# A change to a kernel

A Trainium2 kernel in raw Bass. Each change is traced through the code before it is run; then its result is given, and at the end why.

## The inputs

From the reference program:

~~~python
kernel_name = 'mk_xattn_ffn_d4_seqx_r8_612d60'
~~~

The reference program's inputs, by name, type and shape:

~~~text
x: float32 [8, 128, 128]
ctx_1024: float32 [8, 128, 128]
L0_xattn_wq_w: float32 [128, 128]
L0_xattn_wq_b: float32 [128]
L0_xattn_wk_w: float32 [128, 128]
L0_xattn_wk_b: float32 [128]
L0_xattn_wv_w: float32 [128, 128]
L0_xattn_wv_b: float32 [128]
L0_xattn_wo_w: float32 [128, 128]
L0_xattn_wo_b: float32 [128]
L0_ffn_Wg: float32 [128, 8]
L0_ffn_gamma: float32 [8, 128]
L0_ffn_beta: float32 [8, 128]
L0_ffn_W1: float32 [8, 128, 512]
L0_ffn_b1: float32 [8, 512]
L0_ffn_W2: float32 [8, 512, 128]
L0_ffn_b2: float32 [8, 128]
L1_xattn_Wk: float32 [128, 128]
L1_xattn_bk: float32 [128]
L1_xattn_Wv: float32 [128, 128]
L1_xattn_bv: float32 [128]
L1_xattn_Wq: float32 [16, 128, 128]
L1_xattn_bq: float32 [16, 128]
L1_xattn_Wo: float32 [2048, 128]
L1_xattn_bo: float32 [128]
L1_xattn_Wg: float32 [128, 512]
L1_xattn_bg: float32 [512]
L1_xattn_Wl: float32 [128, 512]
L1_xattn_bl: float32 [512]
L1_xattn_Wm: float32 [512, 128]
L1_xattn_bm: float32 [128]
L1_xattn_g1: float32 [128]
L1_xattn_b1: float32 [128]
L1_xattn_g2: float32 [128]
L1_xattn_b2: float32 [128]
L1_ffn_Wg: float32 [128, 16]
L1_ffn_bg: float32 [16]
L1_ffn_bias: float32 [16]
L1_ffn_W1: float32 [16, 128, 256]
L1_ffn_b1: float32 [16, 256]
L1_ffn_W2: float32 [16, 256, 128]
L1_ffn_b2: float32 [16, 128]
L2_xattn_Wq: float32 [128, 128]
L2_xattn_bq: float32 [128]
L2_xattn_Wk: float32 [128, 128]
L2_xattn_bk: float32 [128]
L2_xattn_Wv: float32 [128, 128]
L2_xattn_bv: float32 [128]
L2_xattn_Wo: float32 [128, 128]
L2_xattn_bo: float32 [128]
L2_ffn_router_w: float32 [8, 128]
L2_ffn_w_gate: float32 [8, 128, 512]
L2_ffn_w_up: float32 [8, 128, 512]
L2_ffn_w_down: float32 [8, 512, 128]
L3_xattn_w_sim: float32 [384]
L3_xattn_b_sim: float32 [1]
L3_xattn_W_qv: float32 [512, 128]
L3_xattn_b_qv: float32 [128]
L3_ffn_router_w: float32 [8, 128]
L3_ffn_router_b: float32 [8]
L3_ffn_w1: float32 [8, 128, 512]
L3_ffn_b1: float32 [8, 512]
L3_ffn_w2: float32 [8, 512, 128]
L3_ffn_b2: float32 [8, 128]
L3_ffn_gamma: float32 [128]
L3_ffn_beta: float32 [128]
~~~

## The kernel

This version passes the check below. Parts that the changes do not touch are left out, as marked.

~~~python
import concourse.bass as bass
from concourse import mybir
from contextlib import ExitStack
NB, P, D = 8, 128, 128
T = NB * P
H = 16
DH = D // H
E0, F0 = 8, 512
E1, F1 = 16, 256
E2, F2 = 8, 512
F3 = 512
FM = 512
# ... lines 13 to 22 left out
_place(COLS, [("bq0", 1), ("bk0", 1), ("gamma0", E0), ("beta0", E0 + 1), ("b1_0", E0 * F0 // P),
              ("bk1", 1), ("bq1", H), ("bg1", FM // P), ("bl1", FM // P), ("b1_1", E1 * F1 // P),
              ("bq2", 1), ("bk2", 1), ("w1s", 1), ("w2s", 1), ("w3s", 1), ("b1_3", F3 // P)])
_place(ROWS, [("bv0", D), ("bo0", D), ("bv1", D), ("bo1", D), ("bm1", D), ("g1", D), ("be1", D),
              ("g2", D), ("be2", D), ("bv2", D), ("bo2", D), ("b2_3", D), ("g3", D), ("be3", D),
              ("bqv", D), ("rbg", E1), ("rbias", E1), ("bsim", 1)])
_place(SQS, [("wq0", D), ("wk0", D), ("wv0", D), ("wo0", D), ("r0", E0), ("wk1", D), ("wv1", D),
             ("r1", E1), ("wq2", D), ("wk2", D), ("wv2", D), ("wo2", D), ("r2", E2), ("wqv", 4 * D)])
# ... lines 31 to 37 left out
def pipelined(eng, order, groups, iterations, close):
    for stage, n, back in stages(order, groups, True, False):
        stage(0, n)
    close()
    with eng.Fori(1, iterations) as it:
        for stage, n, back in stages(order, groups, True, True):
            stage(it - back, n)
        close()
    for stage, n, back in stages(order, groups, False, True):
        stage(iterations - 1, n)
    close()
class Steps:
    def __init__(self, eng, sem):
        self.eng, self.sem, self.n = eng, sem, 0
    def one(self):
        self.n += 1
        return 1
    def close(self):
# ... lines 56 to 59 left out
def build(nc, x_in, ctx_in, ctxT_in, cols_in, rows_in, sq_in, w0_in, w1q_in, w1o_in, w1m_in, w1_in,
# ... lines 61 to 68 left out
    with ctx:
        def sb(name, shape, dt=F32):
            return ctx.enter_context(nc.sbuf_tensor(name, shape, dt))
        def sem(name):
            return ctx.enter_context(nc.semaphore(name))
        x = sb("x_tok", [P, NB, D])
        xn = sb("xn_tok", [P, NB, D])
        xnT = sb("xn_feat", [D, T])
        ctxT = sb("ctx_feat", [D, T])
        kT = sb("keys_feat", [D, T])
        qT = sb("queries_feat", [D, T])
        iv = sb("values_ctx", [P, NB, D])
        mv = sb("values_state", [P, NB, D])
        xm = iv
        ctx_tok = mv
        att = sb("att_tok", [P, NB, D])
        attT = sb("att_feat", [D, T])
        prob = sb("probabilities", [P, 2, H, P])
        probT = sb("probabilities_keys", [P, 2, H, P])
        scratch = sb("scratch", [P, 10, 512])
        def part(at, **sizes):
# ... lines 90 to 96 left out
        v_wide = part(2, t=32)
        v_kept = part(4, t=32)
        qh = part(0, t=P)
        qmk = part(2, t=P)
        mva = part(4, t=D)
        heads = part(6, t=D)
        headsT = part(8, t=P)
        hT = sb("hidden", [P, 2, 4, 512])
        normed = sb("expert_input", [D, 2, T])
# ... lines 106 to 118 left out
        ident = sb("identity", [P, P])
# ... lines 120 to 150 left out
        batt = probT[0:NB, 1, 8, :]
        batt2 = probT[0:NB, 1, 9, :]
        bstat = sb("row_weights_stats", [NB, 4])
        batt_col = sb("row_weights", [P, NB])
        hc_bar = sb("hc_bar", [D, NB])
        def col(name, i=0, n=1):
            at = COLS[name][0] + i
            return cols[:, bass.ds(at, n)] if not isinstance(at, int) else cols[:, at:at + n]
# ... lines 159 to 161 left out
        def row_b(name):
            return row(name)[:, None, :].broadcast_to([P, NB, D])
        def w(name, i=0, n=None):
            at, size = SQS[name]
            return sq[:, at + i:at + i + (n or size)]
        bank = [ctx.enter_context(nc.psum_tensor(f"bank{i}", [P, 512], F32)) for i in range(8)]
        def b4(i):
            return bank[i][:, :].rearrange("p (a b) -> p a b", a=4)
# ... lines 170 to 183 left out
        dve_steps = sem("dve_steps")
# ... lines 185 to 194 left out
        qkv_ready_pool = sem("qkv_ready_pool")
        qk_ready = sem("qk_ready")
        qk_free = sem("qk_free")
        scores_done = sem("scores_done")
        neg_max_ready = sem("neg_max_ready")
        probs_ready = sem("probs_ready")
        probsT_done = sem("probsT_done")
# ... lines 202 to 209 stand in the diff
        keptT_done = sem("keptT_done")
        v_kept_ready = sem("v_kept_ready")
        att_ready = sem("att_ready")
        exps_done = sem("exps_done")
        scores_free = sem("scores_free")
        inverse_ready = sem("inverse_ready")
        turn_free = sem("turn_free")
# ... lines 217 to 249 left out
        w_in_free = [sem("w_in_free0"), sem("w_in_free1")]
        w_out_free = [sem("w_out_free0"), sem("w_out_free1")]
        y_done = sem("y_done")
        y_free = sem("y_free")
        result_ready = sem("result_ready")
        store_done = sem("store_done")
        x3_sim = sem("x3_sim")
# ... lines 257 to 267 stand in the diff
        x3_bexp = sem("x3_bexp")
        x3_b = sem("x3_b")
        x3_bT = sem("x3_bT")
        x3_bTe = sem("x3_bTe")
        x3_hc = sem("x3_hc")
        x3_feats = sem("x3_feats")
        x3_out = sem("x3_out")
# ... lines 275 to 279 left out
        class FFN:
# ... lines 281 to 283 left out
            def w1(self, part, sub, fc):
                return part[:, sub, fc * P:(fc + 1) * P]
            def up(self, part, sub, fc):
                at = self.FC * P + fc * P
                return part[:, sub, at:at + P]
# ... lines 289 to 303 left out
        def halves(eng, order, f, close, between={}, before_last=None):
# ... lines 305 to 310 left out
            close()
            if iterations > 1:
                with eng.Fori(1, iterations) as i:
                    for stage, n, back in stages(order, groups, True, True):
                        stage(i - back, n)
                    close()
# ... lines 317 to 320 left out
            close()
        @block.sync
        def _(sp):
# ... lines 324 to 328 left out
            sp.dma_start(rows[:, :], rows_in.broadcast_to([P, ROWS["end"]])).then_inc(rows_loaded, 16)
# ... lines 330 to 353 left out
            sp.dma_start(ctx_tok[:, :, :], ctx_in).then_inc(ctx_tok_loaded, 16)
            load_experts(w2_in, ffn2)
            load_weights(w3_in, ffn3, 0)
            for half in range(2):
                sp.wait_ge(result_ready, 1)
                sp.sem_inc(result_ready, -1)
                four = slice(4 * half, 4 * half + 4)
                sp.dma_start(out[:, four, :], x[:, four, :]).then_inc(store_done, 16)
            sp.wait_ge(store_done, 32)
        @block.gpsimd
        def _(pool):
            st = Steps(pool, pool_steps)
            pool.memset(ident[:, :], 0.0).then_inc(st.sem, st.one())
# ... lines 367 to 373 left out
            pool.affine_select(out=ident[:, :], in_=ident[:, :], compare_op=ALU.not_equal,
# ... lines 375 to 394 left out
            st.close()
            def inverse_roots(halves=(0, 1)):
                for half in halves:
                    four = slice(4 * half, 4 * half + 4)
                    pool.wait_ge(var_ready, 1)
                    pool.sem_inc(var_ready, -1)
                    pool.tensor_tensor(rstd[:, four], var_eps[:, four], neg_half[:, four], ALU.pow)\
                        .then_inc(rstd_ready, 1)
            def narrow_attention():
                pool.wait_ge(qkv_ready_pool, 1)
                pool.sem_inc(qkv_ready_pool, -1)
                def spread_queries_keys(it, n):
# ... lines 407 to 409 left out
                    for masked, keys in ((k_mask_hi, in_hi), (k_mask_lo, in_lo)):
                        pool.tensor_tensor(masked[:, n // 4, :, :],
                                           keys[:, 0, tok][:, None, :].broadcast_to([D, 4, P]),
                                           head_mask[:, :, None].broadcast_to([D, 4, P]), ALU.mult)\
# ... lines 414 to 423 left out
                def spread_values(it, n):
                    pool.wait_ge(v_free, 1)
                    pool.sem_inc(v_free, -1)
                    four = [P, 4, 4, 32]
                    v_b = iv[:, bass.ds(2 * it + n // 4, 1), :].rearrange("p b (j c) -> p (b j) c", j=4)
                    pool.tensor_tensor(v_wide[:, n // 4, :, :].rearrange("p (j i) c -> p j i c", j=4),
                                       v_b[:, :, None, :].broadcast_to(four),
                                       slot_mask[:, None, :, :].broadcast_to(four), ALU.mult)\
                        .then_inc(v_ready, 1)
                def normalise(it, n):
                    pool.wait_ge(inverse_ready, 1)
                    pool.sem_inc(inverse_ready, -1)
                    h = slice(4 * (n % 4), 4 * (n % 4) + 4)
                    pool.tensor_tensor(prob[:, n // 4, h, :], prob[:, n // 4, h, :],
                                       r[:, n // 4, h][:, :, None].broadcast_to([P, 4, P]), ALU.mult)\
# ... lines 439 to 442 left out
                pipelined(pool, [(spread_queries_keys, (0, 4), 0), (spread_values, (0, 4), 5),
                                 (normalise, range(8), 5)], 8, NB // 2, st.close)
# ... lines 445 to 448 left out
            def split_weights(f, sub):
                n = slice(0, f.in_columns())
# ... lines 451 to 454 left out
                pool.tensor_scalar(w_hi[:, sub, n], w_in[:, n], 1.0, None, ALU.mult)\
# ... lines 456 to 462 left out
                st.close()
# ... lines 464 to 510 left out
        def _(act):
            st = Steps(act, act_steps)
            def evacuate_transposed(dst, also=(), split=False):
                for half in range(2):
# ... lines 515 to 517 left out
                    act.activation(dst[:, tokens], bank[half][:, :], ACT.Copy).then_inc(st.sem, st.one())
# ... lines 519 to 554 left out
            def wide_attention():
# ... lines 556 to 560 left out
                def copy_headsT(it, n):
                    act.wait_ge(headsT_done, 1)
                    act.sem_inc(headsT_done, -1)
                    act.activation(headsT[:, n % 2, :, :], b4(5), ACT.Copy).then_inc(headsT_ready, 1)
# ... lines 565 to 613 left out
            for g in range(2):
# ... lines 615 to 622 left out
                act.sem_inc(x3_exp, 1)
# ... lines 624 to 632 left out
        def _(pe):
            def mm(o, l, rh, start=True, stop=True, **kw):
                return pe.matmul(o, l, rh, start=start, stop=stop, **kw)
# ... lines 636 to 736 left out
            def wide_attention():
                def queries(it, n):
                    pe.wait_ge(q_free, 1)
                    pe.sem_inc(q_free, -1)
                    for i in range(4):
                        m = mm(b4(0)[:, i, :], wq1[:, 4 * (n % 4) + i, :],
                               xnT[:, bass.ds((2 * it + n // 4) * P, P)])
                    m.then_inc(heads_q_done, 1)
                def scores(it, n):
                    pe.wait_ge(qh_ready, 1)
                    pe.sem_inc(qh_ready, -1)
                    for i in range(4):
                        mm(b4(1 + n % 2)[:, i, :], qh[:, n % 2, i, :],
                           kT[:, bass.ds((2 * it + n // 4) * P, P)])
# ... lines 751 to 754 left out
                    for i in range(4):
                        at = 4 * (n % 2) + i
                        m = mm(bank[7][:, at:at + 1], qmk[:, n % 2, i, :], ones[:, :])
                    m.then_inc(scores_done, 1)
                def turn(it, n):
                    pe.wait_ge(probs_ready, 1)
                    pe.sem_inc(probs_ready, -1)
                    for i in range(4):
                        t = pe.transpose(b4(3)[:, i, :], prob[:, 0, 4 * (n % 2) + i, :], ident[:, :])
                    t.then_inc(probsT_done, 1)
                def values(it, n):
                    pe.wait_ge(probsT_ready, 1)
                    pe.sem_inc(probsT_ready, -1)
                    for i in range(4):
                        m = mm(b4(4)[:, i, :], probT[:, 0, 4 * (n % 2) + i, :],
                               iv[:, bass.ds(2 * it + n // 4, 1), :].rearrange("p a b -> p (a b)"))
                    m.then_inc(pv_done, 1)
                def turn_heads(it, n):
                    pe.wait_ge(heads_ready, 1)
                    pe.sem_inc(heads_ready, -1)
                    for i in range(4):
                        t = pe.transpose(b4(5)[:, i, :], heads[:, n % 2, i, :], ident[:, :])
                    t.then_inc(headsT_done, 1)
                def output(it, n):
# ... lines 779 to 783 left out
                    for i in range(4):
                        h = 4 * (n % 4) + i
                        m = mm(bank[6][:, 0:D], headsT[:, n % 2, i, :], wo1[:, h, :],
# ... lines 787 to 792 left out
                pipelined(pe, [(queries, range(8), 0), (scores, range(8), 1), (output, range(8), 5),
# ... lines 794 to 801 left out
            def route(weight, experts, src):
                for b in range(NB):
                    m = mm(bank[7][:, b * experts:(b + 1) * experts], src[:, b * P:(b + 1) * P], weight)
                m.then_inc(router_done, 1)
            def turn_weights(experts):
                pe.wait_ge(cw_ready, 1)
                pe.sem_inc(cw_ready, -1)
                for b in range(NB):
                    t = pe.transpose(b4(6 + b // 4)[0:experts, b % 4, :], cw[:, b, 0:experts], ident[:, :])
                t.then_inc(cwT_done, 1)
            def bias_products(b2, experts):
# ... lines 813 to 815 left out
                for b in range(NB):
                    m = mm(b4(6 + b // 4)[:, b % 4, :], cwT[0:experts, b * P:(b + 1) * P], b2[0:experts, :])
# ... lines 818 to 820 left out
            def ffn(f, b2=None):
                def hidden(i, n):
# ... lines 823 to 831 left out
                    tokens = slice(half * 512, (half + 1) * 512)
                    for fc in range(f.FC):
# ... lines 834 to 838 left out
                        m = split_products(bank[at_bank][:, :],
                                           lambda part: f.w1((w_lo, w_hi)[part], sub, fc),
                                           lambda part: (in_lo, in_hi)[part][:, at, tokens], True, True)
                        if f.gated:
                            m = split_products(bank[3 + at_bank][:, :],
                                               lambda part: f.up((w_lo, w_hi)[part], sub, fc),
                                               lambda part: (in_lo, in_hi)[part][:, at, tokens],
                                               True, True)
                        m.then_inc(h_done, 1)
                def output(i, n):
# ... lines 849 to 856 left out
                    for t in range(4):
                        tokens = slice(t * P, (t + 1) * P)
                        for fc in range(f.FC):
                            m = mm(b4(f.output_bank(n))[:, t, :], hT[:, half, fc, tokens], f.w2(sub, fc),
# ... lines 861 to 878 left out
            project(w("wq0"), xnT, 6)
# ... lines 880 to 886 left out
            route(w("r0"), E0, xnT)
# ... lines 888 to 899 left out
            project(w("wk1"), xnT, 2)
            project_tok(w("wv1"), xnT, 4)
# ... lines 902 to 905 left out
            transpose_tiles(iv, norm_tok_ready)
# ... lines 907 to 912 left out
            route(w("r1"), E1, xnT)
# ... lines 914 to 919 left out
            project(w("wq2"), xnT, 6)
            pe.wait_ge(qkv_ready, 1)
            pe.sem_inc(qkv_ready, -1)
            narrow_attention(True)
            attention_output(w("wo2"))
            transpose_tiles(xn, norm_tok_ready)
            pe.wait_ge(feat_ready, 1)
            pe.sem_inc(feat_ready, -1)
            route(w("r2"), E2, xnT)
            ffn(ffn2)
# ... lines 930 to 968 stand in the diff
                m = mm(bank[2][:, 16 + b:17 + b], xn[:, b, :], batt_col[:, b:b + 1])
# ... lines 970 to 981 stand in the diff
            ffn(ffn3)
        @block.vector
        def _(dve):
            st = Steps(dve, dve_steps)
            def norm_stats(half, src, eps):
                batches = range(4 * half, 4 * half + 4)
                four = slice(4 * half, 4 * half + 4)
                dve.wait_ge(st.sem, st.n)
                for b in batches:
                    dve.bn_stats(stats[:, b, :], src[:, b, :]).then_inc(st.sem, st.one())
                dve.wait_ge(st.sem, st.n)
                for b in batches:
                    dve.bn_aggr(mean_var[:, b, :], stats[:, b, :]).then_inc(st.sem, st.one())
                dve.wait_ge(st.sem, st.n)
                dve.tensor_scalar(var_eps[:, four], mean_var[:, four, 1], eps, None, ALU.add)\
                    .then_inc(st.sem, st.one())
                dve.wait_ge(st.sem, st.n)
                dve.sem_inc(var_ready, 1)
            def norm_apply(half, src, dst, give=None, gamma=None, shift=None):
                batches = range(4 * half, 4 * half + 4)
                if gamma:
                    for b in batches:
                        dve.scalar_tensor_tensor(src[:, b, :], src[:, b, :], mean_var[:, b, 0:1],
                                                 row(gamma), ALU.subtract, ALU.mult)\
# ... lines 1006 to 1009 left out
                for b in batches:
                    if gamma:
                        dve.scalar_tensor_tensor(dst[:, b, :], src[:, b, :], rstd[:, b:b + 1], shift(b),
                                                 ALU.mult, ALU.add).then_inc(st.sem, st.one())
                    else:
                        dve.tensor_scalar(dst[:, b, :], src[:, b, :], mean_var[:, b, 0:1], rstd[:, b:b + 1],
                                          ALU.subtract, ALU.mult).then_inc(st.sem, st.one())
# ... lines 1017 to 1019 left out
            def norm_half(half, src, dst, eps, *args):
                norm_stats(half, src, eps)
                norm_apply(half, src, dst, *args)
            def norm_x():
                for half in range(2):
                    norm_stats(half, x, 1e-5)
# ... lines 1026 to 1029 left out
            def add_row_to_x(name):
                dve.tensor_tensor(x[:, :, :], x[:, :, :], row_b(name), ALU.add).then_inc(st.sem, st.one())
                dve.wait_ge(st.sem, st.n)
            def x_of(b):
                return x[:, b, :]
            def copy_projected(dst, at, bias, scale):
                for half in range(2):
                    dve.wait_ge(projected, 1)
                    dve.sem_inc(projected, -1)
                    dve.tensor_scalar(dst[:, half * 512:(half + 1) * 512], bank[at + half][:, :],
                                      col(bias), scale, ALU.add, ALU.mult).then_inc(st.sem, st.one())
            def split_keys():
                dve.wait_ge(st.sem, st.n)
                dve.tensor_copy(in_hi[:, 0, :], kT[:, :]).then_inc(st.sem, st.one())
                dve.wait_ge(st.sem, st.n)
                dve.tensor_tensor(in_lo[:, 0, :], kT[:, :], in_hi[:, 0, :], ALU.subtract)\
                    .then_inc(st.sem, st.one())
            def copy_values(dst, at, bias):
                for half in range(2):
                    dve.wait_ge(projected, 1)
                    dve.sem_inc(projected, -1)
                    dve.tensor_tensor(dst[:, 4 * half:4 * half + 4, :], b4(at + half),
                                      row(bias)[:, None, :].broadcast_to([P, 4, D]), ALU.add)\
                        .then_inc(st.sem, st.one())
            def narrow_attention(prune):
                def maxima(it, n):
# ... lines 1056 to 1059 left out
                    dve.tensor_reduce(neg_max[:, n, :], b4(n % 2), X_AX, ALU.max, negate=True)\
                        .then_inc(neg_max_ready, 1)
                def inverse_sums(it, n):
                    dve.wait_ge(exps_done, 1)
                    dve.sem_inc(exps_done, -1)
                    h = slice(4 * (n % 4), 4 * (n % 4) + 4)
                    dve.reciprocal(r[:, n // 4, h], z[:, n // 4, h]).then_inc(st.sem, st.one())
                    dve.wait_ge(st.sem, st.n)
                    dve.sem_inc(inverse_ready, 1)
                def copy_probsT(it, n):
# ... lines 1070 to 1072 left out
                    dve.tensor_copy(probT[:, n // 4, h:h + 4, :], b4(2 + n % 2)).then_inc(st.sem, st.one())
# ... lines 1074 to 1076 left out
                def copy_out(it, n):
# ... lines 1078 to 1081 left out
                    dve.tensor_copy(attT[:, bass.ds((2 * it + n // 4) * P, P)], bank[6 + n // 4][:, 0:P])\
# ... lines 1083 to 1085 left out
                def column_sums(it, n):
                    dve.wait_ge(probsT_copied, 1)
                    dve.sem_inc(probsT_copied, -1)
                    h = slice(4 * (n % 4), 4 * (n % 4) + 4)
                    dve.tensor_reduce(col_sum[:, n // 4, h], probT[:, n // 4, h, :], X_AX, ALU.add)\
# ... lines 1091 to 1094 left out
                def rank(it, n):
                    dve.wait_ge(ranked_done, 1)
                    dve.sem_inc(ranked_done, -1)
                    dve.tensor_scalar(ranked[:, 0:P], bank[5][0:H, P - 1::-1][:, 0:P], -1.0, None,
                                      ALU.mult).then_inc(st.sem, st.one())
# ... lines 1100 to 1117 left out
                def keep_values(it, n):
# ... lines 1119 to 1122 left out
                    dve.tensor_tensor(v_kept[:, n // 4, :, :], v_wide[:, n // 4, :, :],
                                      bank[5][:, 256:256 + H][:, :, None].broadcast_to([P, H, 32]), ALU.mult)\
# ... lines 1125 to 1128 left out
                if prune:
                    order = [(maxima, range(8), 0), (inverse_sums, range(8), 1), (rank, (3, 7), 5),
                             (keep_values, (3, 7), 6), (column_sums, range(8), 4), (copy_out, (3, 7), 8)]
                else:
                    order = [(maxima, range(8), 0), (inverse_sums, range(8), 1), (copy_out, (3, 7), 5),
                             (copy_probsT, range(8), 3)]
                st.close()
                pipelined(dve, order, 8, NB // 2, st.close)
                dve.sem_inc(att_ready, 1)
            def attention_output(bias):
                dve.tensor_tensor(x[:, :, :], x[:, :, :], row_b(bias), ALU.add).then_inc(st.sem, st.one())
                dve.wait_ge(st.sem, st.n)
                for half in range(2):
                    dve.wait_ge(y_attn_done, 1)
                    dve.sem_inc(y_attn_done, -1)
                    part = x[:, 4 * half:4 * half + 4, :]
                    dve.tensor_tensor(part, part, b4(2 + half), ALU.add).then_inc(st.sem, st.one())
                    norm_stats(half, x, 1e-5)
            def mlp_norm(half):
                norm_half(half, att, xm, 1e-6, norm_tok_ready, "g1", lambda b: row("be1"))
            def wide_attention():
                def queries(it, n):
# ... lines 1151 to 1153 left out
                    dve.tensor_tensor(qh[:, n % 2, :, :], b4(0),
                                      cols[:, at:at + 4][:, :, None].broadcast_to([P, 4, P]), ALU.add)\
# ... lines 1156 to 1160 left out
                def maxima(it, n):
                    dve.wait_ge(scores_done, 1)
                    dve.sem_inc(scores_done, -1)
                    own = bank[7][:, 4 * (n % 2):4 * (n % 2) + 4]
                    m = row_max[:, n % 2, :]
                    dve.tensor_reduce(m, b4(1 + n % 2), X_AX, ALU.max).then_inc(st.sem, st.one())
# ... lines 1167 to 1169 left out
                    dve.tensor_scalar(neg_max[:, n, :], m, -SC1, None, ALU.mult).then_inc(st.sem, st.one())
                    dve.wait_ge(st.sem, st.n)
                    dve.scalar_tensor_tensor(self_arg[:, n % 2, :], own, SC1, neg_max[:, n, :],
                                             ALU.mult, ALU.add).then_inc(st.sem, st.one())
# ... lines 1174 to 1176 left out
                def weights(it, n):
                    dve.wait_ge(probs_ready_dve, 1)
                    dve.sem_inc(probs_ready_dve, -1)
                    four = slice(4 * (n % 2), 4 * (n % 2) + 4)
                    total, inv = z[:, 1, four], r[:, 0, 4 * (n % 4):4 * (n % 4) + 4]
                    dve.tensor_tensor(total, z[:, 0, four], self_exp[:, n % 2, :], ALU.add)\
                        .then_inc(st.sem, st.one())
                    dve.wait_ge(st.sem, st.n)
                    dve.reciprocal(inv, total).then_inc(st.sem, st.one())
                    dve.wait_ge(st.sem, st.n)
                    dve.tensor_tensor(self_w[:, n % 2, :], self_exp[:, n % 2, :], inv, ALU.mult)\
# ... lines 1188 to 1190 left out
                def heads_out(it, n):
# ... lines 1192 to 1195 left out
                    for i in range(4):
                        dve.scalar_tensor_tensor(heads[:, n % 2, i, :], b4(4)[:, i, :],
                                                 r[:, 0, 4 * (n % 4) + i:4 * (n % 4) + i + 1],
                                                 mva[:, n % 2, i, :], ALU.mult, ALU.add)\
# ... lines 1200 to 1202 left out
                def residual(it, n):
                    if isinstance(it, int) and (it, n) == (NB // 2 - 1, 7):
                        mlp_norm(0)
                    dve.wait_ge(wo_done, 1)
                    dve.sem_inc(wo_done, -1)
                    b = bass.ds(2 * it + n // 4, 1)
                    dve.tensor_tensor(att[:, b, :], xn[:, b, :], bank[6][:, 0:D][:, None, :], ALU.add)\
                        .then_inc(st.sem, st.one())
# ... lines 1211 to 1218 stand in the diff
                lg = logits[:, :, 0:experts]
                dve.tensor_copy(lg, bank[7][:, 0:NB * experts].rearrange("p (b e) -> p b e", b=NB))\
                    .then_inc(st.sem, st.one())
                for bias in biases:
                    dve.wait_ge(st.sem, st.n)
                    dve.tensor_tensor(lg, lg, row(bias)[:, None, :].broadcast_to([P, NB, experts]), ALU.add)\
                        .then_inc(st.sem, st.one())
# ... lines 1226 to 1240 left out
                dve.tensor_scalar(w_a[:, :], gap_exp[:, :], 1.0, None, ALU.add).then_inc(st.sem, st.one())
                dve.wait_ge(st.sem, st.n)
                dve.reciprocal(w_a[:, :], w_a[:, :]).then_inc(st.sem, st.one())
                dve.wait_ge(st.sem, st.n)
                dve.tensor_tensor(w_b[:, :], w_a[:, :], gap_exp[:, :], ALU.mult).then_inc(st.sem, st.one())
                full = [P, NB, experts]
                number = expert_no[:, 0:experts][:, None, :].broadcast_to(full)
                for o, i, weight in ((cw, 0, w_a), (cw_b, 1, w_b)):
                    dve.wait_ge(st.sem, st.n)
                    dve.tensor_tensor(o[:, :, 0:experts], number,
                                      best_no[:, :, i:i + 1].broadcast_to(full), ALU.is_equal)\
                        .then_inc(st.sem, st.one())
                    dve.wait_ge(st.sem, st.n)
                    dve.tensor_tensor(o[:, :, 0:experts], o[:, :, 0:experts],
                                      weight[:, :, None].broadcast_to(full), ALU.mult)\
                        .then_inc(st.sem, st.one())
                dve.wait_ge(st.sem, st.n)
                dve.tensor_tensor(cw[:, :, 0:experts], cw[:, :, 0:experts], cw_b[:, :, 0:experts], ALU.add)\
# ... lines 1259 to 1262 left out
            def copy_weights(experts):
                dve.wait_ge(cwT_done, 1)
                dve.sem_inc(cwT_done, -1)
                for half in range(2):
                    dve.tensor_copy(cwT[0:experts, half * 512:(half + 1) * 512],
                                    bank[6 + half][0:experts, :]).then_inc(st.sem, st.one())
                dve.wait_ge(st.sem, st.n)
                dve.sem_inc(cwT_ready, 1)
            def add_biases():
                dve.wait_ge(bias_done, 1)
                dve.sem_inc(bias_done, -1)
                for half in range(2):
                    part = x[:, 4 * half:4 * half + 4, :]
                    dve.tensor_tensor(part, part, b4(6 + half), ALU.add).then_inc(st.sem, st.one())
                dve.wait_ge(st.sem, st.n)
                dve.sem_inc(bias_free, 1)
            def split_input():
                for half in range(2):
                    tokens = slice(half * 512, (half + 1) * 512)
                    dve.wait_ge(input_hi_ready, 1)
                    dve.sem_inc(input_hi_ready, -1)
                    dve.tensor_tensor(in_lo[:, 0, tokens], xnT[:, tokens], in_hi[:, 0, tokens],
                                      ALU.subtract).then_inc(input_ready, 1)
            def scaled_input(e, sub):
                for half in range(2):
                    tokens = slice(half * 512, (half + 1) * 512)
                    for part in (in_hi, normed):
                        dve.tensor_scalar(part[:, sub, tokens], kT[:, tokens], col("gamma0", e),
                                          col("beta0", e), ALU.mult, ALU.add).then_inc(st.sem, st.one())
                    dve.wait_ge(st.sem, st.n)
                    dve.tensor_tensor(in_lo[:, sub, tokens], normed[:, sub, tokens],
                                      in_hi[:, sub, tokens], ALU.subtract).then_inc(input_ready, 1)
            def ffn(f, finish, between={}, before_last=None):
                def gate(i, n):
                    half = n % 2
                    for fc in range(f.FC):
                        dve.wait_ge(g_done, 1)
                        dve.sem_inc(g_done, -1)
                        h, up = hT[:, half, fc, :], bank[3 + f.hidden_bank(n, fc)][:, :]
                        if f.up_bias:
                            dve.scalar_tensor_tensor(h, up, col(f.up_bias, fc), h, ALU.add, ALU.mult)\
                                .then_inc(h_ready, 1)
                        else:
                            dve.tensor_tensor(h, up, h, ALU.mult).then_inc(h_ready, 1)
                def next_input(i, n):
                    scaled_input(2 * i + n // 2 + 1, 1 - n // 2)
                def output(i, n):
# ... lines 1310 to 1313 left out
                    finish(2 * i + n // 2, n, b4(f.output_bank(n)))
# ... lines 1315 to 1321 left out
                st.close()
                halves(dve, order, f, st.close, between, before_last)
            def combine(e, n, ps):
                for t in range(4):
                    b = 4 * (n % 2) + t
                    dve.scalar_tensor_tensor(x[:, b, :], ps[:, t, :], cw[:, b, bass.ds(e, 1)],
                                             x[:, b, :], ALU.mult, ALU.add).then_inc(st.sem, st.one())
            def residual_into(dst):
                def finish(e, n, ps):
                    part = dst[:, 4 * n:4 * n + 4, :]
                    dve.tensor_tensor(part, part, ps, ALU.add).then_inc(st.sem, st.one())
# ... lines 1333 to 1339 left out
            copy_projected(kT, 2, "bk0", 1.0)
            copy_values(iv, 4, "bv0")
# ... lines 1342 to 1350 left out
            for half in range(2):
                norm_apply(half, x, xn, norm_tok_ready)
                norm_stats(half, xn, 1e-6)
# ... lines 1354 to 1358 left out
            def weights0():
                route(E0, [], give=[cw_ready])
                dve.tensor_tensor(cw_sum[:, :], w_a[:, :], w_b[:, :], ALU.add).then_inc(st.sem, st.one())
                dve.wait_ge(st.sem, st.n)
                for b in range(NB):
                    dve.scalar_tensor_tensor(x[:, b, :], xn[:, b, :], cw_sum[:, b:b + 1], x[:, b, :],
                                             ALU.mult, ALU.add).then_inc(st.sem, st.one())
# ... lines 1366 to 1370 left out
            copy_projected(kT, 2, "bk1", 1.0)
            copy_values(iv, 4, "bv1")
# ... lines 1373 to 1377 left out
            dve.tensor_tensor(xn[:, :, :], xn[:, :, :], row_b("bo1"), ALU.add).then_inc(st.sem, st.one())
# ... lines 1379 to 1383 left out
            add_row_to_x("be2")
            dve.tensor_tensor(mv[:, :, :], xm[:, :, :], row_b("bm1"), ALU.add).then_inc(st.sem, st.one())
# ... lines 1386 to 1395 left out
            copy_projected(kT, 2, "bk2", 1.0)
            copy_values(iv, 4, "bv2")
# ... lines 1398 to 1400 left out
            copy_projected(qT, 6, "bq2", SC0)
            dve.wait_ge(st.sem, st.n)
            dve.sem_inc(qkv_ready, 1)
            dve.sem_inc(qkv_ready_pool, 1)
            narrow_attention(True)
            attention_output("bo2")
            for half in range(2):
# ... lines 1408 to 1413 stand in the diff
            dve.tensor_scalar(qT[:, :], xnT[:, :], col("w3s"), col("w2s"), ALU.mult, ALU.add)\
# ... lines 1415 to 1420 stand in the diff
                four = slice(4 * g, 4 * g + 4)
                dve.tensor_reduce(m_sim[:, four], b4(g), X_AX, ALU.max).then_inc(st.sem, st.one())
                dve.wait_ge(st.sem, st.n)
                dve.tensor_scalar(neg_max[:, g, :], m_sim[:, four], -1.0, None, ALU.mult)\
# ... lines 1425 to 1430 stand in the diff
            dve.tensor_scalar(m_sim[:, :], m_sim[:, :], row("bsim"), None, ALU.add)\
                .then_inc(st.sem, st.one())
            dve.wait_ge(st.sem, st.n)
            dve.sem_inc(x3_m, 1)
            dve.wait_ge(x3_mT, 1)
            dve.sem_inc(x3_mT, -1)
            dve.tensor_copy(batt[:, :], bank[3][0:NB, 0:P]).then_inc(st.sem, st.one())
            dve.wait_ge(st.sem, st.n)
            dve.tensor_reduce(bstat[:, 0:1], batt[:, :], X_AX, ALU.max, negate=True)\
                .then_inc(st.sem, st.one())
# ... lines 1441 to 1446 stand in the diff
                dve.wait_ge(st.sem, st.n)
                dve.sem_inc(x3_te, 1)
            dve.wait_ge(x3_bexp, 1)
            dve.sem_inc(x3_bexp, -1)
            dve.reciprocal(bstat[:, 2:3], bstat[:, 1:2]).then_inc(st.sem, st.one())
# ... lines 1452 to 1479 stand in the diff
            dve.wait_ge(st.sem, st.n)
            dve.tensor_tensor(normed[:, 0, :], xnT[:, :], kT[:, :], ALU.mult).then_inc(st.sem, st.one())
            dve.tensor_tensor(normed[:, 1, :].rearrange("p (b t) -> p b t", b=NB),
                              xnT[:, :].rearrange("p (b t) -> p b t", b=NB),
                              hc_bar[:, :, None].broadcast_to([D, NB, P]), ALU.mult)\
# ... lines 1485 to 1496 stand in the diff
            dve.tensor_tensor(mv[:, :, :], xn[:, :, :], row_b("b2_3"), ALU.add).then_inc(st.sem, st.one())
            dve.wait_ge(st.sem, st.n)
            add_row_to_x("be3")
            def last_norm(half):
                norm_half(half, mv, x, 1e-5, result_ready, "g3", x_of)
            ffn(ffn3, residual_into(mv), {}, lambda: last_norm(0))
            last_norm(1)
def kernel(**inputs):
# ... lines 1505 to 1512 left out
    def weights(a):
# ... lines 1514 to 1528 left out
    sq = np.concatenate([
# ... lines 1530 to 1532 left out
        weights(g["L3_xattn_W_qv"][None])[0]], axis=1)
    arrays = {
# ... lines 1535 to 1538 left out
        "w0_in": np.concatenate([g["L0_ffn_W1"], weights(g["L0_ffn_W2"])], axis=2),
        "w1q_in": g["L1_xattn_Wq"].transpose(1, 0, 2),
        "w1o_in": g["L1_xattn_Wo"].reshape(H, D, D).transpose(1, 0, 2),
        "w1m_in": np.concatenate([g["L1_xattn_Wg"], g["L1_xattn_Wl"], weights(g["L1_xattn_Wm"][None])[0]], axis=1),
        "w1_in": np.concatenate([g["L1_ffn_W1"], weights(g["L1_ffn_W2"])], axis=2),
        "w2_in": np.concatenate([g["L2_ffn_w_gate"], g["L2_ffn_w_up"], weights(g["L2_ffn_w_down"])], axis=2),
        "w3_in": np.concatenate([g["L3_ffn_w1"][0], weights(g["L3_ffn_w2"][0:1])[0]], axis=1),
# ... lines 1546 to 1555 left out
~~~

## The check

Each version is built for the chip and then run in the instruction-level simulator with its race detector on. The run must end, and the outputs must be finite and agree with the reference within bounds. A version can fail by a data race, a semaphore race, a deadlock, NaN or inf, wrong values, a read of memory that it has not written, or a refusal by the build. The simulator fills memory that was never written with NaN and refuses most reads of bytes that still belong to an earlier tile.

## Change 1, to the kernel above

~~~diff
--- before.py
+++ after.py
@@ -202,8 +202,6 @@
         probsT_ready = sem("probsT_ready")
         out_done = sem("out_done")
         out_free = sem("out_free")
-        inv_ready = sem("inv_ready")
-        colsum_done = sem("colsum_done")
         colsum_ready = sem("colsum_ready")
         ranked_done = sem("ranked_done")
         kept_ready = sem("kept_ready")
@@ -257,11 +255,11 @@
         x3_sims = sem("x3_sims")
         x3_neg = sem("x3_neg")
         x3_exp = sem("x3_exp")
+        x3_own = sem("x3_own")
+        x3_prob = sem("x3_prob")
         x3_t = sem("x3_t")
         x3_te = sem("x3_te")
         x3_pv = sem("x3_pv")
-        x3_hq = sem("x3_hq")
-        x3_hqT = sem("x3_hqT")
         x3_m = sem("x3_m")
         x3_mT = sem("x3_mT")
         x3_arg = sem("x3_arg")
@@ -930,39 +928,44 @@
             transpose_tiles(xn, norm_tok_ready)
             pe.wait_ge(feat_ready, 1)
             pe.sem_inc(feat_ready, -1)
-            for b in range(NB):
-                m = mm(bank[2][:, b:b + 1], xnT[:, b * P:(b + 1) * P], col("w1s"))
             pe.wait_ge(x3_sim, 1)
             pe.sem_inc(x3_sim, -1)
             for b in range(NB):
                 m = mm(b4(b // 4)[:, b % 4, :], qT[:, b * P:(b + 1) * P], ctxT[:, b * P:(b + 1) * P])
                 if b % 4 == 3:
                     m.then_inc(x3_sims, 1)
+            for b in range(NB):
+                m = mm(bank[2][:, b:b + 1], xnT[:, b * P:(b + 1) * P], col("w1s"))
+            m.then_inc(x3_own, 1)
             pe.wait_ge(ctx_tok_loaded, 16)
             pe.wait_ge(x3_m, 1)
             pe.sem_inc(x3_m, -1)
             pe.transpose(bank[3][0:NB, 0:P], m_sim[:, :], ident[:, :]).then_inc(x3_mT, 1)
             for g in range(2):
-                pe.wait_ge(x3_exp, 1)
-                pe.sem_inc(x3_exp, -1)
+                pe.wait_ge(x3_prob, 1)
+                pe.sem_inc(x3_prob, -1)
                 for i in range(4):
                     t = pe.transpose(b4(4 + g)[:, i, :], prob[:, 0, 4 * g + i, :], ident[:, :])
                 t.then_inc(x3_t, 1)
+            def project_features(banks, features):
+                for b in range(NB):
+                    t = slice(b * P, (b + 1) * P)
+                    for i in features:
+                        m = mm(b4(banks + b // 4)[:, b % 4, :], feats[i][:, t], w("wqv", i * D, D),
+                               start=(i == features[0]), stop=(i == features[-1]))
+                    if b % 4 == 3:
+                        m.then_inc(x3_out, 1)
+            feats = (xnT, kT, normed[:, 0, :], normed[:, 1, :])
+            project_features(0, [0])
             for g in range(2):
                 pe.wait_ge(x3_te, 1)
                 pe.sem_inc(x3_te, -1)
                 for i in range(4):
-                    m = mm(b4(6 + g)[:, i, :], probT[:, 0, 4 * g + i, :], ctx_tok[:, 4 * g + i, :])
+                    m = mm(b4(6 + g)[:, i, :], ctx_tok[:, 4 * g + i, :], probT[:, 0, 4 * g + i, :])
                 m.then_inc(x3_pv, 1)
             pe.wait_ge(x3_b, 1)
             pe.sem_inc(x3_b, -1)
             pe.transpose(bank[3][:, 256:256 + NB], batt[:, :], ident[0:NB, 0:NB]).then_inc(x3_bT, 1)
-            for g in range(2):
-                pe.wait_ge(x3_hq, 1)
-                pe.sem_inc(x3_hq, -1)
-                for i in range(4):
-                    t = pe.transpose(b4(4 + g)[:, i, :], iv[:, 4 * g + i, :], ident[:, :])
-                t.then_inc(x3_hqT, 1)
             pe.wait_ge(x3_bTe, 1)
             pe.sem_inc(x3_bTe, -1)
             for b in range(NB):
@@ -970,12 +973,7 @@
             m.then_inc(x3_hc, 1)
             pe.wait_ge(x3_feats, 1)
             pe.sem_inc(x3_feats, -1)
-            for b in range(NB):
-                t = slice(b * P, (b + 1) * P)
-                for i, src in enumerate((xnT[:, t], kT[:, t], normed[:, 0, t], normed[:, 1, t])):
-                    m = mm(b4(b // 4)[:, b % 4, :], src, w("wqv", i * D, D), start=(i == 0), stop=(i == 3))
-                if b % 4 == 3:
-                    m.then_inc(x3_out, 1)
+            project_features(4, [1, 2, 3])
             transpose_tiles(xn, norm_tok_ready)
             pe.wait_ge(feat_ready, 1)
             pe.sem_inc(feat_ready, -1)
@@ -1211,8 +1209,8 @@
                     dve.wait_ge(st.sem, st.n)
                     dve.sem_inc(wo_free, 1)
                 st.close()
-                pipelined(dve, [(residual, (3, 7), 6), (heads_out, range(8), 4), (weights, range(8), 2),
-                                (queries, range(8), 0), (maxima, range(8), 1)], 8, NB // 2, st.close)
+                pipelined(dve, [(residual, (3, 7), 6), (heads_out, range(8), 4), (queries, range(8), 0),
+                                (weights, range(8), 2), (maxima, range(8), 1)], 8, NB // 2, st.close)
             def route(experts, biases, give=()):
                 dve.wait_ge(router_done, 1)
                 dve.sem_inc(router_done, -1)
@@ -1408,6 +1406,15 @@
                 norm_apply(half, x, xn, norm_tok_ready)
             split_input()
             ffn(ffn2, combine, {0: lambda: route(E2, [])}, next_norm)
+            def add_features(banks):
+                dve.wait_ge(st.sem, st.n)
+                for half in range(2):
+                    dve.wait_ge(x3_out, 1)
+                    dve.sem_inc(x3_out, -1)
+                    part = x[:, 4 * half:4 * half + 4, :]
+                    dve.tensor_tensor(part, part, b4(banks + half), ALU.add).then_inc(st.sem, st.one())
+                    if banks == 4:
+                        norm_stats(half, x, 1e-5)
             norm_half(1, x, xn, 1e-5, norm_tok_ready)
             dve.wait_ge(feat_ready_dve, 1)
             dve.sem_inc(feat_ready_dve, -1)
@@ -1415,6 +1422,7 @@
                 .then_inc(st.sem, st.one())
             dve.wait_ge(st.sem, st.n)
             dve.sem_inc(x3_sim, 1)
+            add_row_to_x("bqv")
             for g in range(2):
                 dve.wait_ge(x3_sims, 1)
                 dve.sem_inc(x3_sims, -1)
@@ -1425,6 +1433,8 @@
                     .then_inc(st.sem, st.one())
                 dve.wait_ge(st.sem, st.n)
                 dve.sem_inc(x3_neg, 1)
+            dve.wait_ge(x3_own, 1)
+            dve.sem_inc(x3_own, -1)
             dve.tensor_tensor(m_sim[:, :], m_sim[:, :], bank[2][:, 0:NB], ALU.add)\
                 .then_inc(st.sem, st.one())
             dve.wait_ge(st.sem, st.n)
@@ -1441,6 +1451,15 @@
             dve.wait_ge(st.sem, st.n)
             dve.sem_inc(x3_arg, 1)
             for g in range(2):
+                dve.wait_ge(x3_exp, 1)
+                dve.sem_inc(x3_exp, -1)
+                four = slice(4 * g, 4 * g + 4)
+                dve.reciprocal(r[:, 0, four], z[:, 0, four]).then_inc(st.sem, st.one())
+                dve.wait_ge(st.sem, st.n)
+                dve.tensor_tensor(prob[:, 0, four, :], prob[:, 0, four, :],
+                                  r[:, 0, four][:, :, None].broadcast_to([P, 4, P]), ALU.mult)\
+                    .then_inc(x3_prob, 1)
+            for g in range(2):
                 dve.wait_ge(x3_t, 1)
                 dve.sem_inc(x3_t, -1)
                 dve.tensor_copy(probT[:, 0, 4 * g:4 * g + 4, :], b4(4 + g)).then_inc(st.sem, st.one())
@@ -1452,28 +1471,17 @@
             dve.wait_ge(st.sem, st.n)
             dve.tensor_scalar(batt[:, :], batt2[:, :], bstat[:, 2:3], None, ALU.mult)\
                 .then_inc(st.sem, st.one())
-            dve.reciprocal(r[:, 0, 0:NB], z[:, 0, 0:NB]).then_inc(st.sem, st.one())
             dve.wait_ge(st.sem, st.n)
             dve.sem_inc(x3_b, 1)
+            dve.wait_ge(x3_bT, 1)
+            dve.sem_inc(x3_bT, -1)
+            dve.tensor_copy(batt_col[:, :], bank[3][:, 256:256 + NB]).then_inc(st.sem, st.one())
+            dve.wait_ge(st.sem, st.n)
+            dve.sem_inc(x3_bTe, 1)
             for g in range(2):
                 dve.wait_ge(x3_pv, 1)
                 dve.sem_inc(x3_pv, -1)
-                four = slice(4 * g, 4 * g + 4)
-                dve.tensor_tensor(iv[:, four, :], b4(6 + g),
-                                  r[:, 0, four][:, :, None].broadcast_to([P, 4, D]), ALU.mult)\
-                    .then_inc(st.sem, st.one())
-                dve.wait_ge(st.sem, st.n)
-                dve.sem_inc(x3_hq, 1)
-            dve.wait_ge(x3_bT, 1)
-            dve.sem_inc(x3_bT, -1)
-            dve.tensor_copy(batt_col[:, :], bank[3][:, 256:256 + NB]).then_inc(st.sem, st.one())
-            dve.wait_ge(st.sem, st.n)
-            dve.sem_inc(x3_bTe, 1)
-            for g in range(2):
-                dve.wait_ge(x3_hqT, 1)
-                dve.sem_inc(x3_hqT, -1)
-                dve.tensor_copy(kT[:, g * 512:(g + 1) * 512], bank[4 + g][:, :]).then_inc(st.sem, st.one())
-            add_row_to_x("bqv")
+                dve.tensor_copy(kT[:, g * 512:(g + 1) * 512], bank[6 + g][:, :]).then_inc(st.sem, st.one())
             dve.wait_ge(x3_hc, 1)
             dve.sem_inc(x3_hc, -1)
             dve.tensor_copy(hc_bar[:, :], bank[2][:, 16:16 + NB]).then_inc(st.sem, st.one())
@@ -1485,12 +1493,8 @@
                 .then_inc(st.sem, st.one())
             dve.wait_ge(st.sem, st.n)
             dve.sem_inc(x3_feats, 1)
-            for half in range(2):
-                dve.wait_ge(x3_out, 1)
-                dve.sem_inc(x3_out, -1)
-                part = x[:, 4 * half:4 * half + 4, :]
-                dve.tensor_tensor(part, part, b4(half), ALU.add).then_inc(st.sem, st.one())
-                norm_stats(half, x, 1e-5)
+            add_features(0)
+            add_features(4)
             for half in range(2):
                 norm_apply(half, x, xn, norm_tok_ready)
             split_input()
~~~

### Trace

1. The diff, hunk by hunk.
- Semaphores: `inv_ready`, `colsum_done`, `x3_hq` and `x3_hqT` go; `x3_own` and `x3_prob` come.
- PE: the `w1s` products (bank 2, columns 0-7) move behind the similarities and increment `x3_own`. The `prob` transposes wait on `x3_prob`. `project_features(0, [0])` writes banks 0-1 early. The value product swaps its operands (banks 6-7). The `iv` transposes go. `project_features(4, [1, 2, 3])` writes banks 4-5.
- DVE wide attention: `queries` and `weights` swap places.
- DVE last cross attention: `add_features` is new, "bqv" is added early, there is a wait on `x3_own`, `prob` is normalised in place, the `batt_col` copy moves up, `kT` is copied from banks 6-7, and two adds replace one.

2. Names. `project_features` closes over `feats`, which is assigned before the first call. Every printed use of `x3_hq` and `x3_hqT` is removed. No printed line uses `inv_ready` or `colsum_done`; lines left out cannot be checked. The semaphore count falls by two.

3. Wide attention order. Does moving `queries` before `weights` close a cycle? In tick k DVE now runs residual(k-6), heads_out(k-4), queries(k), weights(k-2), maxima(k-1).
- Tick 0: only queries(0), which needs PE queries(0).
- Tick 2: queries(2), weights(0), maxima(1). PE queries(2) needs `q_free` from DVE queries(1), given in tick 1.
- Middle tick 6: queries(6) comes before weights(4). The printed use of weights(4) is `self_w` and `r`, which feed `mva` and heads_out(4) in DVE tick 8. PE `turn_heads` for group 4 can only follow that, so PE queries(6) does not need it.
- Drain: no queries stage remains, so the swap has no effect.

Buffers: `qh[:, n % 2]` for group 6 replaces group 4, whose scores were consumed by maxima(4) in tick 5. `queries` touches `qh` and bank 0; `weights` touches `z`, `r`, `self_exp` and `self_w`. Both still precede maxima(k-1), so `self_exp` and `z` are consumed no later relative to `neg_max`. The Pool and Act lags are left out; the printed stages leave at least two ticks of slack. No cycle follows.

4. `w1s` products. Before, `x3_sims` covered them, because matmuls complete in program order. Now they follow the second `x3_sims` increment, so could DVE read bank 2 early? `dve.wait_ge(x3_own, 1)` stands before the add that reads `bank[2][:, 0:NB]`, and `m.then_inc(x3_own, 1)` sits on the last product. While PE writes bank 2, DVE and Act read banks 0 and 1 only. The later write at columns 16-23 comes after PE took `x3_m`, which DVE gives after that add. Ordered.

5. "bqv" into `x`. DVE has just passed `dve.wait_ge(st.sem, st.n)`, so the reads of `x` in `norm_half(1, x, xn, ...)` and the combine writes are complete. `xn` was already formed without the bias, as before. `add_row_to_x` ends in its own wait. Same sum, earlier.

6. Normalising `prob`. For g = 0 DVE waits `x3_exp`, takes the reciprocal of `z[:, 0, 0:4]` into `r`, waits on `st.sem`, then multiplies `prob[:, 0, 0:4, :]`. The multiply carries `.then_inc(x3_prob, 1)`, so PE transposes only finished data. For g = 1 the columns are 4-7. The Act lines before `act.sem_inc(x3_exp, 1)` are left out, but PE's read of `prob` relied on that same signal. The multiply has no `st` increment; does any later DVE instruction overwrite `prob` or `r` here? None does; the old reciprocal into `r` is removed. `x3_prob` goes 0 to at most 2, with PE taking one each time.

7. Early feature product in banks 0-1. Their readers were the DVE maxima and the Act exponentials. Maxima of bank 1 complete before `x3_neg`; Act's second group completes before the second `x3_exp`; DVE takes that before the second `x3_prob`; PE takes that before the transposes and then `project_features(0, [0])`. So both readers of both banks are ordered. `xnT` is stable, since Act rewrites it only after the next `transpose_tiles`. With `features = [0]`, each product has start and stop both true.

8. Banks 0-1 must hold until `add_features(0)`. PE writes in between go to banks 6, 7, 3, 2, 4 and 5. The following `transpose_tiles` needs `norm_tok_ready`, which DVE gives in `norm_apply` after both `add_features` calls. They survive.

9. Value product. lhsT = `ctx_tok[:, b, :]` is [keys, D] and rhs = `probT` is [keys, queries]. TensorE gives lhsT.T @ rhs, so the output is [D, queries], the transpose of the old product. The weights are already divided by their sums along the free dimension before the transpose. Bank 6+g then equals the old `kT` half, columns 512g to 512g+511. The result is the same feature.

10. Waits lost with the `iv` block. `x3_hq` told PE that banks 6-7 were read; after the value product PE does not write those again, and DVE gives `x3_feats` after the `kT` copies. `x3_hqT` guarded banks 4-5, now rewritten by `project_features(4, ...)`. The earlier readers there are the `probT` copies, followed by the `st` wait and `x3_te`, which PE takes twice. No printed line of this section reads `iv` any more.

11. Running the handshakes. DVE: x3_own, x3_mT, x3_exp twice, x3_t twice, x3_bexp, gives x3_b, x3_bT, gives x3_bTe, x3_pv twice, x3_hc, gives x3_feats, x3_out four times. PE: x3_m, x3_prob twice, early product, x3_te twice (giving x3_pv twice), x3_b, gives x3_bT, x3_bTe, gives x3_hc, x3_feats. Each PE wait is met by a DVE give that does not lie behind that PE step. Act needs only `x3_neg` and `x3_arg` on the printed names, both given before DVE waits on `x3_exp` and `x3_bexp`. No deadlock.

12. `x3_out` now gets four increments. Could the wait for bank 4 be met by bank 1's increment? All four come from PE matmuls, which complete in order. DVE subtracts one after each wait, so wait k needs increment k: banks 0, 1, 4, 5. Even if the value stands at 3 or 4 at the first wait, banks 0 and 1 are complete. Only one engine increments.

13. Features. `kT` copies and `hc_bar` carry `st` increments; `dve.wait_ge(st.sem, st.n)` precedes `normed[:, 0, :]` = `xnT` * `kT`. PE reads `kT` and `normed` after `x3_feats`. For [1, 2, 3], start is true at i = 1 and stop at i = 3, one group after another in a bank, so clearing the written-bits harms no open sum.

14. `add_features(0)` starts with an `st` wait; its two adds touch disjoint halves. `add_features(4)` starts with another, so each half has its first add finished. `norm_stats` waits again before reading. Each add has only one PSUM input, which VectorE allows.

15. Weighing. The riskiest new access is the early write of banks 0-1 over the similarities. It is closed by the second `pe.wait_ge(x3_prob, 1)`, behind DVE's wait on `x3_exp`. The stage swap is second, with part of its code left out. No printed line leads to a fault, so the forecast is that the version passes.

Verdict before the run: it passes the check (chance of passing: 90 in 100).

### Result

The version passed the check.

## Why change 1 passed

A near version failed with a data race:

~~~text
RaceCondition: Single-core race (core 0)
READ(x_tok) without proper synchronization with prior op WRITE(x_tok) which is DVE instruction #1496, but this READ is only synchronized with DVE instructions through #1495.
Prior Instruction I-8049 : DVE TensorTensor out=[dt.float32@x_tok_set:[[1024, 128], [1, 512]]] in=[dt.float32@x_tok_set:[[1024, 128], [1, 512]], dt.float32@bank0_set:[[512, 128], [1, 512]]] op=AluOpType.add  update:S[dve_steps]++1
Current Instruction I-8055 : DVE TensorTensor out=[dt.float32@x_tok_set:[[1024, 128], [1, 512]]] in=[dt.float32@x_tok_set:[[1024, 128], [1, 512]], dt.float32@bank4_set:[[512, 128], [1, 512]]] op=AluOpType.add  update:S[dve_steps]++1
~~~

From that version to this one:

~~~diff
--- before.py
+++ after.py
@@ -1408,4 +1408,5 @@
             ffn(ffn2, combine, {0: lambda: route(E2, [])}, next_norm)
             def add_features(banks):
+                dve.wait_ge(st.sem, st.n)
                 for half in range(2):
                     dve.wait_ge(x3_out, 1)
~~~

The riskiest place is the second pass over `x`. The old code added one four-product sum to each half. Now `add_features(0)` adds banks 0 and 1, and `add_features(4)` reads the same `x` halves again to add banks 4 and 5. `dve.wait_ge(x3_out, 1)` orders only PE's bank writes, not the Vector engine's own earlier write of `x`.

The line that closes this is `dve.wait_ge(st.sem, st.n)` at the head of `add_features`. In the second call, `st.n` counts both adds of the first call. The second half is covered again by the wait that opens `norm_stats`.

The near version lacks only that line. Its message names the pair: I-8049 writes the first half of `x` from `bank0` as DVE instruction #1496, and I-8055 reads that half with `bank4`, synchronised only through #1495. The rule comes from the message and agrees with the Trainium skill's VectorE page, where the DRAIN does not make a same-engine read after write safe.

That page also says one intervening DVE op removed the staleness it measured. Here the second-half add stands between the pair, so harm on a chip from the near version is unclear (not run).

The trace in hindsight. The forecast was right. Step 14 decided it: it places the opening wait before the second adds and names the wait in `norm_stats`. Step 15 ranked the early write of banks 0-1 as riskiest, while the near version broke on `x`.

Step 3 is false in "the printed stages leave at least two ticks of slack". `maxima` has lag 1 and `weights` lag 2, so they are one tick apart.

Steps 3, 7 and 11 lean on left-out lines: where `q_free` is given, what Act finishes before `act.sem_inc(x3_exp, 1)`, and what Act waits on. The pass settles these doubts for the simulator only.

To carry over. When one accumulating add into a buffer is split into two passes on VectorE, check that a wait or an explicit drain orders the second pass after the first pass's writes; here the wait for the matmuls does not cover them.
